# A change to a kernel

A Trainium2 kernel in raw Bass. Each change is traced through the code before it is run; then its result is given, and at the end why.

## The inputs

From the reference program:

~~~python
kernel_name = 'mk_macaron_d1_jaxref_r8_06abbe'
_drawn_inputs = setup_inputs
def setup_inputs(seed: int=0):
    np.random.seed(seed)
    _w = jnp.asarray
    def _L0_attn_setup():
        import jax, jax.numpy as jnp
        import numpy as np
        EMBED = 128
        HEADS = 16
        key = jax.random.key(seed)
        ks = jax.random.split(key, 6)
        N, S = (1, 512)
        half = EMBED // 2
        x = jax.random.normal(ks[0], (N, S, EMBED), dtype=jnp.float32)
        Wq = jax.random.normal(ks[1], (half, half), dtype=jnp.float32) * 0.02
        Wk = jax.random.normal(ks[2], (half, half), dtype=jnp.float32) * 0.02
        Wv = jax.random.normal(ks[3], (half, half), dtype=jnp.float32) * 0.02
        Wo = jax.random.normal(ks[4], (EMBED, half), dtype=jnp.float32) * 0.02
        bo = jnp.zeros((EMBED,), dtype=jnp.float32)
        return {'x': x, 'Wq': Wq, 'Wk': Wk, 'Wv': Wv, 'Wo': Wo, 'bo': bo}
    _L0_attn_in = _L0_attn_setup()
    def _L0_ffn_setup():
        import jax, jax.numpy as jnp
        import numpy as np
        E, TOP_K, D, H = (8, 2, 128, 256)
        B, S = (2, 256)
        key = jax.random.key(seed)
        ks = jax.random.split(key, 10)
        s = 0.02
        return {'x': jax.random.normal(ks[0], (B, S, D), dtype=jnp.float32), 'gate_w': jax.random.normal(ks[1], (E, D), dtype=jnp.float32) * s, 'gate_b': jnp.zeros((E,), dtype=jnp.float32), 'w0': jax.random.normal(ks[2], (E, H, D), dtype=jnp.float32) * s, 'b0': jnp.zeros((E, H), dtype=jnp.float32), 'w1': jax.random.normal(ks[3], (E, H, D), dtype=jnp.float32) * s, 'b1': jnp.zeros((E, H), dtype=jnp.float32), 'w2': jax.random.normal(ks[4], (E, D, H), dtype=jnp.float32) * s, 'b2': jnp.zeros((E, D), dtype=jnp.float32)}
    _L0_ffn_in = _L0_ffn_setup()
    _d = {'L0_attn_x': _L0_attn_in['x'], 'L0_attn_Wq': _L0_attn_in['Wq'], 'L0_attn_Wk': _L0_attn_in['Wk'], 'L0_attn_Wv': _L0_attn_in['Wv'], 'L0_attn_Wo': _L0_attn_in['Wo'], 'L0_attn_bo': _L0_attn_in['bo'], 'L0_ffn_gate_w': _L0_ffn_in['gate_w'], 'L0_ffn_gate_b': _L0_ffn_in['gate_b'], 'L0_ffn_w0': _L0_ffn_in['w0'], 'L0_ffn_b0': _L0_ffn_in['b0'], 'L0_ffn_w1': _L0_ffn_in['w1'], 'L0_ffn_b1': _L0_ffn_in['b1'], 'L0_ffn_w2': _L0_ffn_in['w2'], 'L0_ffn_b2': _L0_ffn_in['b2']}
    _x0 = _d['L0_attn_x']
    _d['L0_attn_x'] = jax.random.normal(jax.random.fold_in(jax.random.key(seed), 1), (16, 256, 128), dtype=_x0.dtype)
    del _x0
    return _d
def setup_inputs(seed=0):
    import zlib
    import numpy as np
    out = dict(_drawn_inputs(seed))
    spreads = {'L0_attn_bo': (0.0, 0.1),
     'L0_ffn_gate_b': (0.0, 0.1),
     'L0_ffn_b0': (0.0, 0.8),
     'L0_ffn_b1': (0.0, 0.8),
     'L0_ffn_b2': (0.0, 0.1)}
    factors = {'L0_attn_Wq': 8.0,
     'L0_attn_Wk': 8.0,
     'L0_attn_Wv': 8.0,
     'L0_attn_Wo': 8.0,
     'L0_ffn_w0': 8.0,
     'L0_ffn_w1': 8.0,
     'L0_ffn_w2': 7.903}
    for name, (base, spread) in spreads.items():
        noise = np.random.default_rng([zlib.crc32(name.encode()), seed]).standard_normal(out[name].shape)
        drawn = base * np.exp(spread * noise) if base else spread * noise
        out[name] = jnp.asarray(drawn.astype(out[name].dtype))
    for name, factor in factors.items():
        out[name] = (out[name] * factor).astype(out[name].dtype)
    return out
~~~

## The kernel

This version passes the check below. Parts that the changes do not touch are left out, as marked.

~~~python
from contextlib import ExitStack
import concourse.bass as bass
from concourse import mybir
ALU = mybir.AluOpType
ACT = mybir.ActivationFunctionType
AX = mybir.AxisListType
F32 = mybir.dt.float32
F32R = mybir.dt.float32r
BF16 = mybir.dt.bfloat16
U32 = mybir.dt.uint32
I32 = mybir.dt.int32
P = 128
NB, S = 16, 256
TOKENS = NB * S
TILES = TOKENS // P
E, HID = 8, 256
CH = HID // P
UNITS = E * CH
T = 512
TG = T // P
GROUPS = TOKENS // T
NH, DH, HALF = 16, 4, 64
EPS = 1e-5
SLOTS = 256
REGION = TOKENS + SLOTS
LISTED = (2 * TOKENS + E * (SLOTS - 1)) // SLOTS
SPARE = LISTED - 2 * TOKENS // SLOTS
ROWS = E * REGION + SPARE * SLOTS
LIMITS = TOKENS // SLOTS
W1H, W1L, W0H, W0L, W2H, W2L = (i * HID for i in range(6))
WCOLS = 6 * HID
B1, B0, B2, BCOLS = 0, CH, 2 * CH, 2 * CH + 1
def wait(eng, sem, value):
    if value > 0:
        eng.wait_ge(sem, value)
def macaron(nc, x, gate_wT, gate_b, w0T, b0T, w1T, b1T, w2T, b2, wqT, wkT, wvT, woT, bo, out):
    x_dram = x.rearrange("b (p j) d -> p b j d", j=2)
    out_dram = out.rearrange("b (p j) d -> p b j d", j=2)
    kq_dram = nc.dram_tensor("kq_pieces", [NB, 4, 2, HALF, S], BF16)
    x_rows = nc.dram_tensor("x_rows", [ROWS, P], F32)
    y_rows = nc.dram_tensor("y_rows", [LISTED * SLOTS, P], F32)
    with ExitStack() as ctx:
        def sb(name, shape, dt=F32):
            return ctx.enter_context(nc.sbuf_tensor(name, shape, dt))
# ... lines 45 to 47 left out
        before = sb("before", [P, P], BF16)
# ... lines 49 to 61 left out
        ps = ctx.enter_context(nc.psum_tensor("ps", [P, 8, T], F32))
# ... lines 63 to 66 left out
        blocks = experts(nc, ctx, route, const, w_table, b_table, ps, x_rows, y_rows)
# ... lines 68 to 75 left out
def router(nc, c, xs, const, ps, x_rows):
    BANKS = ((6, 7), (2,))
    RX = 4
    def sb(n, shape, dt=F32):
        return c.enter_context(nc.sbuf_tensor(f"route_{n}", shape, dt))
    def sem(n):
        return c.enter_context(nc.semaphore(f"route_{n}"))
# ... lines 83 to 95 left out
    over, blocks = sb("over", [P, E, LIMITS]), sb("blocks", [P, E])
# ... lines 97 to 114 left out
    def bank(g):
        banks = BANKS[g // GROUPS]
        return banks[g % len(banks)]
    def tile(g, t):
        return g % GROUPS * TG + t
    def begin(dve, turn):
        wait(dve, pos_ready, GROUPS * turn)
        nc.vector.memset(run[:, 0, :], 0.0).then_inc(run_ready, 1)
    def dve_stats(dve, g):
        wait(dve, rstd_done, g - 1)
        for t in range(TG):
            i = nc.vector.bn_stats(stats[:, t, :], xs[:, tile(g, t), :])
        i.then_inc(bn_done, 1)
        dve.wait_ge(bn_done, g + 1)
        nc.vector.memset(spare[:, 0:1], 0.0)
        for t in range(TG):
            i = nc.vector.bn_aggr(mv[:, g % 2, t, :], stats[:, t, :])
        i.then_inc(stats_ready, 1)
        dve.wait_ge(stats_ready, g + 1)
        nc.vector.tensor_scalar(vare[:, g % 2], mv[:, g % 2, :, 1], EPS, None, ALU.add).then_inc(vare_ready, 1)
    def pool_rstd(pool, g):
        pool.wait_ge(vare_ready, g + 1)
        wait(pool, xn_ready, g - 1)
        nc.gpsimd.tensor_tensor(rstd[:, g % 2], vare[:, g % 2], const["neg_half"][:], ALU.pow).then_inc(rstd_done, 1)
    def dve_norm(dve, g):
        dve.wait_ge(rstd_done, g + 1)
        wait(dve, xT_ready, g - RX + 1)
        wait(dve, sent[g % RX], 16 * 2 * TG * (g // RX))
        for t in range(TG):
            i = nc.vector.tensor_scalar(xn[:, g % RX, t, :], xs[:, tile(g, t), :], mv[:, g % 2, t, 0:1],
                                        rstd[:, g % 2, t:t + 1], ALU.subtract, ALU.mult)
        i.then_inc(xn_ready, 1)
    def pe_transpose(pe, g):
        pe.wait_ge(xn_ready, g + 1)
        wait(pe, prod_done, g - len(BANKS[g // GROUPS]) + 1)
        for t in range(TG):
            mm = pe.transpose(ps[:, bank(g), t * P:(t + 1) * P], xn[:, g % RX, t, :], const["ident"][:])
        mm.then_inc(xT_ready, 1)
    def act_hi(act, g):
        act.wait_ge(xT_ready, g + 1)
        wait(act, logits_ready, g)
        nc.scalar.activation(x_hi[:], ps[:, bank(g), :], ACT.Copy).then_inc(xhi_done, 1)
    def dve_lo(dve, g):
        dve.wait_ge(xhi_done, g + 1)
        nc.vector.tensor_tensor(x_lo[:], ps[:, bank(g), :], x_hi[:].bitcast(F32), ALU.subtract).then_inc(xsplit_ready, 1)
    def pe_logits(pe, g):
        pe.wait_ge(xsplit_ready, g + 1)
        for t in range(TG):
            o = ps[:, bank(g), t * 2 * E:(t + 1) * 2 * E]
            pe.matmul(o, x_hi[:, t * P:(t + 1) * P], const["gw_hl"][:], start=True, stop=False)
            mm = pe.matmul(o, x_lo[:, t * P:(t + 1) * P], const["gw_h0"][:], start=False, stop=True)
        mm.then_inc(logits_ready, 1)
# ... lines 167 to 186 left out
    def act_tanh(act, g):
        act.wait_ge(diff_ready, g + 1)
        wait(act, w12_done, g)
        nc.scalar.activation(th[:], diff[:], ACT.Tanh, scale=0.5).then_inc(tanh_ready, 1)
    def dve_weights(dve, g):
        dve.wait_ge(tanh_ready, g + 1)
        cols = slice(g * TG, (g + 1) * TG)
        nc.vector.tensor_scalar(w12[:, 0, cols], th[:], 0.25, 0.25, ALU.mult, ALU.add)
        nc.vector.tensor_scalar(w12[:, 1, cols], th[:], -0.25, 0.25, ALU.mult, ALU.add).then_inc(w12_done, 1)
    def dve_pick(dve, g):
        dve.wait_ge(topf_done, g + 1)
        choice = top_f[:].rearrange("p t r -> p r t").unsqueeze(3).broadcast_to([P, 2, TG, E])
        nc.vector.tensor_tensor(pick[:, g % GROUPS], const["iota"].unsqueeze(1).unsqueeze(1).broadcast_to([P, 2, TG, E]), choice,
                                ALU.is_equal).then_inc(match_done, 1)
        dve.wait_ge(match_done, g + 1)
        wait(dve, pos_ready, g)
        nc.vector.tensor_tensor(hot[:], pick[:, g % GROUPS, 0], pick[:, g % GROUPS, 1], ALU.add).then_inc(hot_ready, 1)
        dve.wait_ge(hot_ready, g + 1)
        nc.vector.tensor_reduce(gained[:], hot[:].rearrange("p t e -> p e t"), AX.X, ALU.add).then_inc(gained_done, 1)
        dve.wait_ge(gained_done, g + 1)
        nc.vector.tensor_tensor(run[:, (g + 1) % 2], run[:, g % 2], gained[:], ALU.add).then_inc(run_ready, 1)
# ... lines 208 to 218 left out
        mm = pe.matmul(o, const["ones"][:], run[:, g % 2].unsqueeze(1).broadcast_to([P, TG, E]), start=False, stop=True)
        mm.then_inc(pos_ready, 1)
    def dve_positions(dve, g):
        dve.wait_ge(pos_ready, g + 1)
        o = ps[:, bank(g), 64:64 + TG * E].rearrange("p (t e) -> p t e", e=E)
        nc.vector.tensor_tensor(prod[:], pick[:, g % GROUPS], o.unsqueeze(1).broadcast_to([P, 2, TG, E]), ALU.mult).then_inc(prod_done, 1)
        dve.wait_ge(prod_done, g + 1)
        nc.vector.tensor_reduce(place[:], prod[:], AX.X, ALU.add).then_inc(place_done, 1)
        dve.wait_ge(place_done, g + 1)
        nc.vector.scalar_tensor_tensor(out=rows[:, :, g * TG:(g + 1) * TG], in0=top_f[:].rearrange("p t r -> p r t"),
                                       scalar=float(REGION), in1=place[:], op0=ALU.mult, op1=ALU.add).then_inc(rows_ready, 1)
    def pool_send(pool, g, ts=range(TG)):
        pool.wait_ge(rows_ready, g + 1)
        for t in ts:
            for r in range(2):
                to = bass.IndirectOffsetOnAxis(ap=rows[:, r, g * TG + t:g * TG + t + 1], axis=0)
                nc.gpsimd.indirect_dma_start(out=x_rows[:, :], out_offset=to, in_=xn[:, g % RX, t, :],
                                             in_offset=None).then_inc(sent[g % RX], 16)
    def all_sent(eng, turn):
        for i in range(RX):
            eng.wait_ge(sent[i], 16 * 2 * TG * len(range(i, GROUPS * (turn + 1), RX)))
    def dve_list(dve, turn):
# ... lines 241 to 244 left out
        nc.vector.tensor_tensor(over[:], total.unsqueeze(2).broadcast_to([P, E, LIMITS]),
                                const["limit"].unsqueeze(1).broadcast_to([P, E, LIMITS]), ALU.is_gt).then_inc(list_step, 1)
        dve.wait_ge(list_step, done + 1)
        nc.vector.tensor_reduce(blocks[:], over[:], AX.X, ALU.add).then_inc(list_step, 1)
        dve.wait_ge(list_step, done + 2)
        nc.vector.tensor_tensor(summed[:], blocks[:].unsqueeze(1).broadcast_to([P, E, E]),
                                const["upto"].rearrange("p (a b) -> p a b", b=E), ALU.mult).then_inc(list_step, 1)
        nc.vector.tensor_scalar(skip[:], blocks[:], -float(SLOTS), float(REGION), ALU.mult, ALU.add).then_inc(list_step, 1)
        dve.wait_ge(list_step, done + 4)
        nc.vector.tensor_reduce(ends[:], summed[:], AX.X, ALU.add).then_inc(list_step, 1)
# ... lines 255 to 269 left out
    def dve_find(dve, turn):
        dve.wait_ge(list_step, 11 * (turn + 1))
        nc.vector.tensor_tensor(gaps[:], pick[:].rearrange("p g r t e -> p (g r t) e"),
                                gap[:].unsqueeze(1).broadcast_to([P, GROUPS * 2 * TG, E]), ALU.mult).then_inc(find_step, 1)
        dve.wait_ge(find_step, 2 * turn + 1)
        nc.vector.tensor_reduce(moved[:], gaps[:], AX.X, ALU.add).then_inc(find_step, 1)
        dve.wait_ge(find_step, 2 * turn + 2)
        own = rows[:, :, turn * TILES:(turn + 1) * TILES].rearrange("p r (g t) -> p g r t", t=TG)
        nc.vector.tensor_tensor(y_at[:, turn], own, moved[:].rearrange("p (g r t) -> p g r t", r=2, t=TG),
                                ALU.subtract).then_inc(found, 1)
    def y_offset(turn, tile, r):
        g, t = divmod(tile, TG)
        return bass.IndirectOffsetOnAxis(ap=y_at[:, turn, g, r, t:t + 1], axis=0)
# ... lines 283 to 287 left out
def experts(nc, c, route, const, w_table, b_table, ps, x_rows, y_rows):
    XR, WR, AR, YR = 4, 4, 3, 3
    H1, H0, XT, Y, YT = (0, 1), (2, 3), 4, 5, 6
    AHEAD, Y_LAG, ROW_LAG = 2, 2, 3
    def sem(n):
        return c.enter_context(nc.semaphore(f"experts_{n}"))
# ... lines 294 to 300 left out
    def allocate(late, turn):
        def sb(n, shape, dt=F32):
            m[n] = late.enter_context(nc.sbuf_tensor(f"experts{turn}_{n}", shape, dt))
# ... lines 304 to 314 left out
    def steps(turn, before, after):
        own = range(turn * LISTED, (turn + 1) * LISTED)
        return range(own.start - before, own.stop + after), own
    def pe_x(pe, j):
        pe.wait_ge(x_in[j % XR], 16 * (j // XR + 1))
        wait(pe, xlo_done, j)
        for i in range(2):
            mm = pe.transpose(ps[:, XT, i * P:(i + 1) * P], m["x"][:, j % XR, i, :], const["ident"][:])
        mm.then_inc(xT_ready, 1)
# ... lines 324 to 336 left out
    def pe_second(pe, j):
        pe.wait_ge(hi_done, j + 1)
        wait(pe, y_copied, j)
        w, o = m["w"][:, j % WR], ps[:, Y, 0:SLOTS]
        for k in range(CH):
            hi = m["act_hi"][:, j % AR, k]
            pe.matmul(o, w[:, W2H + k * P:W2H + (k + 1) * P], hi, start=(k == 0), stop=False)
            pe.matmul(o, w[:, W2L + k * P:W2L + (k + 1) * P], hi, start=False, stop=False)
        pe.wait_ge(lo_done, j + 1)
        for k in range(CH):
            mm = pe.matmul(o, w[:, W2H + k * P:W2H + (k + 1) * P], m["act_lo"][:, j % AR, k], start=False, stop=(k == CH - 1))
        mm.then_inc(y_ready, 1)
    def pe_rows(pe, j):
        pe.wait_ge(y_copied, j + 1)
        wait(pe, rows_done, j)
        for i in range(2):
            mm = pe.transpose(ps[:, YT, i * P:(i + 1) * P], m["y"][:, j % 2, i * P:(i + 1) * P], const["ident"][:])
        mm.then_inc(yT_ready, 1)
    def pe(pe, turn):
        js, own = steps(turn, AHEAD, ROW_LAG)
        for j in js:
            if j in own:
                pe_first(pe, j)
            if j + AHEAD in own:
                pe_x(pe, j + AHEAD)
            if j - Y_LAG in own:
                pe_second(pe, j - Y_LAG)
            if j - ROW_LAG in own:
                pe_rows(pe, j - ROW_LAG)
    def act_silu(act, j, k):
        act.wait_ge(h1_ready, j + 1)
        wait(act, act_done, CH * (j - 1))
        nc.scalar.activation(m["silu"][:, j % 2, k], ps[:, H1[j % 2], k * SLOTS:(k + 1) * SLOTS], ACT.Silu,
                             bias=m["b"][:, j % WR, B1 + k:B1 + k + 1]).then_inc(silu_done, 1)
    def act_xhi(act, j):
        act.wait_ge(xT_ready, j + 1)
        wait(act, h0_ready, j - 1)
        nc.scalar.activation(m["x_hi"][:, j % 2, :], ps[:, XT, 0:SLOTS], ACT.Copy).then_inc(xhi_done, 1)
    def act_hi(act, j):
        act.wait_ge(act_done, CH * (j + 1))
        wait(act, y_ready, j - AR + 1)
        nc.scalar.activation(m["act_hi"][:, j % AR].rearrange("p k t -> p (k t)"),
                             m["act"][:, j % 2].rearrange("p k t -> p (k t)"), ACT.Copy).then_inc(hi_done, 1)
    def act_y(act, j):
        act.wait_ge(y_ready, j + 1)
        wait(act, yT_ready, j - 1)
        nc.scalar.activation(m["y"][:, j % 2, :], ps[:, Y, 0:SLOTS], ACT.Identity,
                             bias=m["b"][:, j % WR, B2:B2 + 1]).then_inc(y_copied, 1)
    def act(act, turn):
        js, own = steps(turn, AHEAD, Y_LAG)
        for j in js:
            if j in own:
                for k in range(CH):
                    act_silu(act, j, k)
            if j + AHEAD in own:
                act_xhi(act, j + AHEAD)
            if j in own:
                act_hi(act, j)
            if j - Y_LAG in own:
                act_y(act, j - Y_LAG)
    def dve_act(dve, j, k):
        dve.wait_ge(h0_ready, j + 1)
        dve.wait_ge(silu_done, CH * j + k + 1)
        wait(dve, lo_done, j - 1)
        nc.vector.scalar_tensor_tensor(out=m["act"][:, j % 2, k], in0=ps[:, H0[j % 2], k * SLOTS:(k + 1) * SLOTS],
                                       scalar=m["b"][:, j % WR, B0 + k:B0 + k + 1], in1=m["silu"][:, j % 2, k],
                                       op0=ALU.add, op1=ALU.mult).then_inc(act_done, 1)
    def dve_xlo(dve, j):
        dve.wait_ge(xhi_done, j + 1)
        nc.vector.tensor_tensor(m["x_lo"][:, j % 2, :], ps[:, XT, 0:SLOTS], m["x_hi"][:, j % 2, :].bitcast(F32),
                                ALU.subtract).then_inc(xlo_done, 1)
    def dve_lo(dve, j):
        dve.wait_ge(hi_done, j + 1)
        wait(dve, y_ready, j - AR + 1)
        nc.vector.tensor_tensor(m["act_lo"][:, j % AR], m["act"][:, j % 2], m["act_hi"][:, j % AR].bitcast(F32),
                                ALU.subtract).then_inc(lo_done, 1)
    def dve_rows(dve, j):
        dve.wait_ge(yT_ready, j + 1)
        wait(dve, y_out[j % YR], 16 * (j // YR))
        nc.vector.tensor_copy(m["y_tokens"][:, j % YR], ps[:, YT, 0:SLOTS].rearrange("p (i d) -> p i d", d=P)).then_inc(rows_done, 1)
    def dve(dve, turn):
        js, own = steps(turn, AHEAD, ROW_LAG)
        for j in js:
            if j in own:
                for k in range(CH):
                    dve_act(dve, j, k)
            if j + AHEAD in own:
                dve_xlo(dve, j + AHEAD)
            if j - ROW_LAG in own:
                dve_rows(dve, j - ROW_LAG)
            if j in own:
                dve_lo(dve, j)
    def pool(pool, turn):
        pool.wait_ge(route["list_ready"], 3 * (turn + 1))
        js, own = steps(turn, 0, 0)
        for j in js:
            i = j - own.start
            e = pool.value_load(route["listed"][i:i + 1, turn, 1:2], min_val=0, max_val=E - 1)
            wait(pool, y_copied, j - WR + 1)
            nc.gpsimd.tensor_copy(m["w"][:, j % WR], w_table[:, bass.ds(e, 1), :].rearrange("p a w -> p (a w)")).then_inc(w_ready, 1)
            nc.gpsimd.tensor_copy(m["b"][:, j % WR], b_table[:, bass.ds(e, 1), :].rearrange("p a w -> p (a w)")).then_inc(w_ready, 1)
    def sp(sp, turn):
# ... lines 439 to 446 left out
        for j in js:
# ... lines 448 to 453 left out
            if n in own:
                sp.wait_ge(rows_done, n + 1)
                i = n - own.start
                sp.dma_start(y_rows[i * SLOTS:(i + 1) * SLOTS, :].rearrange("(p i) d -> p i d", i=2), m["y_tokens"][:, n % YR]).then_inc(y_out[n % YR], 16)
    def all_out(eng, turn):
        for i in range(YR):
            eng.wait_ge(y_out[i], 16 * len(range(i, LISTED * (turn + 1), YR)))
    return dict(allocate=allocate, pe=pe, act=act, dve=dve, pool=pool, sp=sp, all_out=all_out)
def attention(nc, c, xs, ident, identb, wqk_hi, wqk_lo, wv_hi, wv_lo, wo_hi, wo_lo, bo_sb,
              neg_half, kq_dram, ps, route, blocks, y_rows):
    NJ = 4
    HG = NH // NJ
    KP, KM = 24, 27
    SCALE = float(P // NH) ** -0.5
    UR = NH
    SBK, O, MISC_A, MISC_B = (3, 4), 5, 6, 7
    SA = (0, 1) * 8
    def sb(n, shape, dt=F32):
        return c.enter_context(nc.sbuf_tensor(f"attn_{n}", shape, dt))
    def sem(n):
        return c.enter_context(nc.semaphore(f"attn_{n}"))
    YG = 4
    qa, ka, va = [], [], []
    ones_rows = sb("ones_rows", [3, S], BF16)
    stats, mv = sb("stats", [P, 2, 6]), sb("mv", [P, 2, 2])
    vare, rstd = sb("vare", [P, 2]), sb("rstd", [P, 2])
    xn = sb("xn", [P, 2, 2, HALF])
    xT = sb("xT", [P, S], F32R)
    kqp = sb("kqp", [P, 3, S], BF16)
    rem = sb("rem", [P, S])
    spare = sb("spare", [P, 1])
    yg = pt = nm = nmr = mp = mT = oT = rsum = otok = osp = oTs = None
    mp_zero, zeros_out, slot0_zeroed = sem("mp_zero"), sem("zeros_out"), sem("slot0_zeroed")
    zeroed, ones_made, ones_in, v_init = sem("zeroed"), sem("ones_made"), sem("ones_in"), sem("v_init")
    bn_done, stats_ready, rstd_done, xn_ready = sem("bn_done"), sem("stats_ready"), sem("rstd_done"), sem("xn_ready")
    vare_ready = sem("vare_ready")
    xT_ready, xhi_done, xT_split = sem("xT_ready"), sem("xhi_done"), sem("xT_split")
    proj_ready, p0_done, v_copied = sem("proj_ready"), sem("p0_done"), sem("v_copied")
    rem_done, p1_done, pieces_ready = sem("rem_done"), sem("p1_done"), sem("pieces_ready")
    pieces_out, ops_in = sem("pieces_out"), sem("ops_in")
    rows_ready, max_done = sem("rows_ready"), sem("max_done")
    m0_done, mr_done, m1_done, m_ready = sem("m0_done"), sem("mr_done"), sem("m1_done"), sem("m_ready")
    mT_ready, mT_copied, m_in = sem("mT_ready"), sem("mT_copied"), sem("m_in")
    cols_ready, exp_done, pv_done = sem("cols_ready"), sem("exp_done"), sem("pv_done")
    oT_copied, otok_ready, recip_done, norm_done = sem("oT_copied"), sem("otok_ready"), sem("recip_done"), sem("norm_done")
    ohi_done, osp_ready, oTs_ready, oTs_copied = sem("ohi_done"), sem("osp_ready"), sem("oTs_ready"), sem("oTs_copied")
    y_ready, x_updated, bias_added = sem("y_ready"), sem("x_updated"), sem("bias_added")
    gathered, scaled = [sem(f"gathered{i}") for i in range(YG)], sem("scaled")
    summed, combined = sem("summed"), sem("combined")
    def first(v, n=1):
        return v < n
    def valid(b):
        return 0 <= b < NB
    def run_steps(eng, step):
        for s in range(NB + 3):
            step(eng, s, s % 4)
    AT = dict(project=3, xT=8, mT=2, otok1=6, oTs=10, out=12, otok0=11, values3=1, values0=5)
    BATCH = dict(project=1, xT=2, mT=-1, otok1=-3, oTs=-3, out=-3, otok0=-2)
    def misc_uses(s, bank):
        uses = []
        for name in ("project", "xT", "otok0") if bank == MISC_A else ("mT", "otok1", "oTs", "out"):
            b = s + BATCH[name]
            semaphore = dict(project=rem_done, xT=xT_split, otok0=norm_done, mT=mT_copied, otok1=norm_done,
                             oTs=oTs_copied, out=x_updated)[name]
            value = dict(otok0=2 * b + 1, otok1=2 * b + 2).get(name, b + 1)
            uses.append((name, b, semaphore, value))
        return [u for u in uses if valid(u[1])]
    def misc_free(eng, b, bank, name):
        s = b - BATCH[name]
        before = misc_uses(s - 1, bank)
        uses = before + misc_uses(s, bank)
        at = len(before) + [u[0] for u in misc_uses(s, bank)].index(name)
        if at:
            _, _, semaphore, value = uses[at - 1]
            wait(eng, semaphore, value)
    ROUTE = 5
    def turn(s, k):
        g, odd = divmod(s - ROUTE, 2)
        return (g, odd * UR + k) if 0 <= g < GROUPS - 1 else (g, None)
    def pe_cols(pe, b, sl, h):
        n = NH * b + h
        if h == 0:
            wait(pe, m_in, 48 * (b + 1))
        if not first(n, 2):
            wait(pe, exp_done, n - 1)
        for kc in range(2):
            mm = pe.matmul(ps[:, SBK[h % 2], kc * S:(kc + 1) * S], ka[sl][:, h, kc * P:(kc + 1) * P],
                           qa[sl][:, h, :], start=True, stop=True)
        mm.then_inc(cols_ready, 1)
    def pe_rows(pe, b, sl, k):
        pair, qc = divmod(k, 2)
        if k == 0:
            wait(pe, ops_in, 16 * 6 * (b + 1))
            if first(b, 4):
                wait(pe, ones_in, 16 * (b + 1))
        ago = (SA[:k][::-1] + SA[::-1]).index(SA[k]) + 1
        n = UR * b + k
        if not first(n, ago):
            wait(pe, max_done, n - ago + 1)
        for j in range(2):
            h = 2 * pair + j
            mm = pe.matmul(ps[:, SA[k], j * S:(j + 1) * S],
                           qa[sl][:, h, qc * P:(qc + 1) * P], ka[sl][:, h, :], start=True, stop=True)
        mm.then_inc(rows_ready, 1)
    def pe_values(pe, b, sl, g):
        if g == 0:
            wait(pe, v_copied, b + 1)
        wait(pe, exp_done, NH * b + NJ * (g + 1))
        if g % 2 == 0 and not first(HG * b + g, 2):
            wait(pe, oT_copied, 2 * b + g // 2)
        for kc in range(2):
            for j in range(NJ):
                mm = pe.matmul(ps[32 * j:32 * j + 32, O, (g % 2) * S:(g % 2 + 1) * S],
                               va[sl][:, kc, NJ * g + j, :], pt[:, g % 2, j, kc * S:(kc + 1) * S],
                               start=(kc == 0), stop=(kc == 1), tile_position=(0, 32 * j))
        mm.then_inc(pv_done, 1)
    def pe_xT(pe, b):
        wait(pe, xn_ready, b + 1)
        misc_free(pe, b, MISC_A, "xT")
        for j in range(2):
            mm = pe.transpose(ps[:, MISC_A, j * P:(j + 1) * P], xn[:, j].rearrange("p a d -> p (a d)"), ident[:])
        mm.then_inc(xT_ready, 1)
    def pe_mT(pe, b):
        wait(pe, m_ready, b + 1)
        misc_free(pe, b, MISC_B, "mT")
        for qc in range(2):
            mm = pe.transpose(ps[:, MISC_B, qc * HALF:(qc + 1) * HALF].bitcast(BF16),
                              mp[:, qc].rearrange("p a h -> p (a h)"), identb[:])
        mm.then_inc(mT_ready, 1)
    def pe_project(pe, b):
        wait(pe, xT_split, b + 1)
        misc_free(pe, b, MISC_A, "project")
        pe.matmul(ps[:, MISC_A, 0:S], wqk_hi[:], xT[:], start=True, stop=False, skip_group_check=True)
        pe.matmul(ps[:, MISC_A, 0:S], wqk_lo[:], xT[:], start=False, stop=True, skip_group_check=True)
        for j in range(2):
            o = ps[:, MISC_A, S + j * HALF:S + (j + 1) * HALF]
            pe.matmul(o, xT[:, j * P:(j + 1) * P], wv_hi[:], start=False, stop=False, skip_group_check=True)
            mm = pe.matmul(o, xT[:, j * P:(j + 1) * P], wv_lo[:], start=False, stop=True, skip_group_check=True)
        mm.then_inc(proj_ready, 1)
    MISC_OTOK = (MISC_A, MISC_B)
    def pe_otok(pe, b, pair):
        wait(pe, oT_copied, 2 * b + pair + 1)
        misc_free(pe, b, MISC_OTOK[pair], f"otok{pair}")
        for g in range(2):
            for qc in range(2):
                mm = pe.transpose(ps[:, MISC_OTOK[pair], (2 * qc + g) * P:(2 * qc + g + 1) * P],
                                  oT[:, g * S + qc * P:g * S + (qc + 1) * P], ident[:])
        mm.then_inc(otok_ready, 1)
    def pe_oTs(pe, b):
        wait(pe, osp_ready, b + 1)
        misc_free(pe, b, MISC_B, "oTs")
        for qc in range(2):
            mm = pe.transpose(ps[:, MISC_B, qc * P:(qc + 1) * P], osp[:, qc].rearrange("p a d -> p (a d)"), ident[:])
        mm.then_inc(oTs_ready, 1)
    def pe_out(pe, b):
        wait(pe, oTs_copied, b + 1)
        misc_free(pe, b, MISC_B, "out")
        for qc in range(2):
            o = ps[:, MISC_B, qc * P:(qc + 1) * P]
            pe.matmul(o, oTs[:, qc * P:(qc + 1) * P], wo_hi[:], start=True, stop=False)
            mm = pe.matmul(o, oTs[:, qc * P:(qc + 1) * P], wo_lo[:], start=False, stop=True)
        mm.then_inc(y_ready, 1)
    def pe_step(pe, s, sl):
        for k in range(UR):
            if valid(s - 2):
                pe_cols(pe, s - 2, (sl - 2) % 4, k)
            if k == AT["project"] and valid(s + 1):
                pe_project(pe, s + 1)
# ... lines 622 to 633 left out
            if valid(s):
                pe_rows(pe, s, sl, k)
            if k == AT["values3"] and valid(s - 3):
                pe_values(pe, s - 3, (sl - 3) % 4, 3)
            if k - AT["values0"] in (0, NJ, 2 * NJ) and valid(s - 2):
                pe_values(pe, s - 2, (sl - 2) % 4, (k - AT["values0"]) // NJ)
# ... lines 640 to 646 left out
    def act_exp(act, b, h):
        g, j = divmod(h, NJ)
        if j == 0 and not first(HG * b + g, 2):
            wait(act, pv_done, HG * b + g - 1)
        wait(act, cols_ready, NH * b + h + 1)
        nc.scalar.activation(pt[:, g % 2, j, :], ps[:, SBK[h % 2], :], ACT.Exp, scale=SCALE).then_inc(exp_done, 1)
    def act_xhi(act, b):
        wait(act, xT_ready, b + 1)
        if not first(b):
            wait(act, proj_ready, b)
        nc.scalar.activation(xT[:], ps[:, MISC_A, 0:S], ACT.Copy).then_inc(xhi_done, 1)
    def act_mT(act, b):
        wait(act, mT_ready, b + 1)
        if not first(b):
            wait(act, m_in, 48 * b)
        nc.scalar.activation(mT[:], ps[0:3 * NH, MISC_B, 0:P].bitcast(BF16), ACT.Copy).then_inc(mT_copied, 1)
    def act_project(act, b, sl):
        wait(act, proj_ready, b + 1)
        if not first(b):
            wait(act, pieces_out, 16 * b)
        nc.scalar.activation(kqp[:, 0, :], ps[:, MISC_A, 0:S], ACT.Copy).then_inc(p0_done, 1)
        if not first(b, 4):
            wait(act, pv_done, HG * (b - 3))
        else:
            wait(act, v_init, 2 * b + 2)
        nc.scalar.activation(va[sl][:, :, :, 0:DH],
                             ps[:, MISC_A, S:S + 2 * HALF].rearrange("p (c h d) -> p c h d", c=2, d=DH),
                             ACT.Copy).then_inc(v_copied, 1)
    def act_oT(act, b, pair):
        wait(act, pv_done, HG * b + 2 * pair + 2)
        if not first(2 * b + pair):
            wait(act, otok_ready, 2 * b + pair)
        nc.scalar.activation(oT[:], ps[:, O, :], ACT.Copy).then_inc(oT_copied, 1)
    def act_oTs(act, b):
        wait(act, oTs_ready, b + 1)
        if not first(b):
            wait(act, y_ready, b)
        nc.scalar.activation(oTs[:], ps[:, MISC_B, 0:S], ACT.Copy).then_inc(oTs_copied, 1)
    def act_piece1(act, b):
        wait(act, rem_done, b + 1)
        nc.scalar.activation(kqp[:, 1, :], rem[:], ACT.Copy).then_inc(p1_done, 1)
    def act_step(act, s, sl):
        for k in range(UR):
            if k == 2 and valid(s - 3):
# ... lines 691 to 695 left out
            if k == 3 and valid(s + 1):
                act_project(act, s + 1, (sl + 1) % 4)
            if k == 3 and valid(s - 1):
                act_mT(act, s - 1)
# ... lines 700 to 710 left out
    def tiles(b):
        return xs[:, 2 * b:2 * b + 2, :]
    def pool_gather(pool, b, t):
        if b == t == 0:
            blocks["all_out"](pool, 0)
            pool.wait_ge(route["found"], 1)
        wait(pool, combined, b - YG + 1)
        for r in range(2):
            nc.gpsimd.indirect_dma_start(out=yg[:, b % YG, t, r, :], out_offset=None, in_=y_rows[:, :],
                                         in_offset=route["y_offset"](0, 2 * b + t, r)).then_inc(gathered[b % YG], 16)
    def pool_combine(pool, b):
        y = yg[:, b % YG]
        pool.wait_ge(gathered[b % YG], 16 * 4 * (b // YG + 1))
        w = route["w12"][:, :, 2 * b:2 * b + 2].rearrange("p r t -> p t r").unsqueeze(3).broadcast_to([P, 2, 2, P])
        nc.gpsimd.tensor_tensor(y, y, w, ALU.mult).then_inc(scaled, 1)
        pool.wait_ge(scaled, b + 1)
        nc.gpsimd.tensor_tensor(y[:, :, 0], y[:, :, 0], y[:, :, 1], ALU.add).then_inc(summed, 1)
        pool.wait_ge(summed, b + 1)
        nc.gpsimd.tensor_tensor(tiles(b), tiles(b), y[:, :, 0], ALU.add).then_inc(combined, 1)
    def pool_rstd(pool, b):
        pool.wait_ge(vare_ready, b + 1)
        nc.gpsimd.tensor_tensor(rstd[:], vare[:], neg_half[:, 0:2], ALU.pow).then_inc(rstd_done, 1)
    def pool_bias(pool, b):
        wait(pool, xn_ready, b + 1)
        nc.gpsimd.tensor_tensor(tiles(b), tiles(b), bo_sb[:].unsqueeze(1).broadcast_to([P, 2, P]),
                                ALU.add).then_inc(bias_added, 1)
    def pool_olow(pool, b):
        wait(pool, ohi_done, b + 1)
        if not first(b):
            wait(pool, oTs_ready, b)
        nc.gpsimd.tensor_tensor(osp[:, :, 1, :], otok[:], osp[:, :, 0, :], ALU.subtract).then_inc(osp_ready, 1)
    def pool_piece2(pool, b):
        wait(pool, p1_done, b + 1)
        nc.gpsimd.tensor_tensor(kqp[:, 2, :], rem[:], kqp[:, 1, :], ALU.subtract).then_inc(pieces_ready, 1)
    def pool_values_init(pool, i):
        pool.memset(va[i][:], 0.0).then_inc(v_init, 1)
        pool.wait_ge(v_init, 2 * i + 1)
        pool.memset(va[i][:, :, :, DH:DH + 1], 1.0).then_inc(v_init, 1)
    def pool_slot_init(pool, i):
        pool.memset(qa[i].bitcast(U32), 0).then_inc(zeroed, 1)
        pool.memset(ka[i].bitcast(U32), 0).then_inc(zeroed, 1)
        pool_values_init(pool, i)
    def pool_step(pool, s, sl):
        if valid(s + 4):
            pool_gather(pool, s + 4, 0)
        g, u = turn(s, 0)
        if u == 0:
            route["pool_rstd"](pool, GROUPS + g)
        if valid(s + 2):
            pool_rstd(pool, s + 2)
        if valid(s + 1):
            pool_piece2(pool, s + 1)
        if valid(s + 4):
            pool_gather(pool, s + 4, 1)
        if first(s, 2):
            pool_slot_init(pool, s + 2)
        if valid(s - 3):
            pool_olow(pool, s - 3)
        if valid(s + 2):
            pool_bias(pool, s + 2)
        if valid(s + 3):
            pool_combine(pool, s + 3)
        if u == 0 and g > 0:
            route["pool_send"](pool, GROUPS + g - 1, range(TG // 2, TG))
        if u == UR:
            route["pool_send"](pool, GROUPS + g, range(TG // 2))
    def dve_route_stats(dve, g):
        dve.wait_ge(x_updated, 2 * g + 2)
        if g == 0:
            route["begin"](dve, 1)
        route["dve_stats"](dve, GROUPS + g)
    def dve_stats(dve, b):
        dve.wait_ge(combined, b + 1)
        if not first(b):
            wait(dve, xn_ready, b)
        for j in range(2):
            i = nc.vector.bn_stats(stats[:, j, :], xs[:, 2 * b + j, :])
        i.then_inc(bn_done, 1)
        wait(dve, bn_done, b + 1)
        nc.vector.memset(spare[:], 0.0)
        for j in range(2):
            i = nc.vector.bn_aggr(mv[:, j, :], stats[:, j, :])
        i.then_inc(stats_ready, 1)
        dve.wait_ge(stats_ready, b + 1)
        nc.vector.tensor_scalar(vare[:], mv[:, :, 1], EPS, None, ALU.add).then_inc(vare_ready, 1)
    def dve_norm(dve, b):
        dve.wait_ge(rstd_done, b + 1)
        if not first(b):
            wait(dve, xT_ready, b)
        for j in range(2):
            i = nc.vector.tensor_scalar(xn[:, j], xs[:, 2 * b + j, 0:HALF].unsqueeze(1).broadcast_to([P, 2, HALF]),
                                        mv[:, j, 0:1], rstd[:, j:j + 1], ALU.subtract, ALU.mult)
        i.then_inc(xn_ready, 1)
    def dve_xlo(dve, b):
        wait(dve, xhi_done, b + 1)
        nc.vector.tensor_tensor(xT[HALF:P, :], ps[HALF:P, MISC_A, 0:S], xT[HALF:P, :].bitcast(F32),
                                ALU.subtract).then_inc(xT_split, 1)
    def dve_rem(dve, b):
        wait(dve, v_copied, b + 1)
        if not first(b):
            wait(dve, pieces_ready, b)
        nc.vector.tensor_tensor(rem[:], ps[:, MISC_A, 0:S], kqp[:, 0, :], ALU.subtract).then_inc(rem_done, 1)
    def dve_max(dve, b, k):
        pair, qc = divmod(k, 2)
        wait(dve, rows_ready, UR * b + k + 1)
        if k == 0 and first(b):
            dve.wait_ge(mp_zero, 1)
        elif k == 0:
            wait(dve, m_ready, b)
        nc.vector.tensor_reduce(nm[:, qc, 2 * pair:2 * pair + 2],
                                ps[:, SA[k], :].rearrange("p (j t) -> p j t", t=S),
                                AX.X, ALU.max, negate=True).then_inc(max_done, 1)
    def dve_m(dve, b):
        wait(dve, max_done, UR * (b + 1))
        if not first(b):
            wait(dve, mT_ready, b)
        nc.vector.tensor_copy(mp[:, :, 0, :], nm[:]).then_inc(m0_done, 1)
        wait(dve, m0_done, b + 1)
        nc.vector.tensor_tensor(nmr[:], nm[:], mp[:, :, 0, :], ALU.subtract).then_inc(mr_done, 1)
        wait(dve, mr_done, b + 1)
        nc.vector.tensor_copy(mp[:, :, 1, :], nmr[:]).then_inc(m1_done, 1)
        wait(dve, m1_done, b + 1)
        nc.vector.tensor_tensor(mp[:, :, 2, :], nmr[:], mp[:, :, 1, :], ALU.subtract).then_inc(m_ready, 1)
    def dve_otok(dve, b, pair):
# ... lines 835 to 843 left out
        nc.vector.tensor_tensor(
            otok[:, :, pair * 32:pair * 32 + 32].rearrange("p c (h d) -> p c h d", d=DH), o[:, :, :, 0:DH],
            rsum[:].rearrange("p c g j -> p c (g j)").unsqueeze(3).broadcast_to([P, 2, 2 * NJ, DH]),
            ALU.mult).then_inc(norm_done, 1)
    def dve_ohi(dve, b):
        wait(dve, norm_done, 2 * b + 2)
        if not first(b):
            wait(dve, oTs_ready, b)
        nc.vector.tensor_copy(osp[:, :, 0, :].bitcast(F32R), otok[:]).then_inc(ohi_done, 1)
    def dve_residual(dve, b):
        wait(dve, y_ready, b + 1)
        wait(dve, bias_added, b + 1)
        t = tiles(b)
        nc.vector.tensor_tensor(t, t, ps[:, MISC_B, 0:S].rearrange("p (t d) -> p t d", d=P), ALU.add).then_inc(x_updated, 1)
    def dve_step(dve, s, sl):
        for k in range(UR):
            if k == 4 and valid(s + 1):
# ... lines 861 to 875 left out
                dve_otok(dve, s - 2, 0)
            if k == UR - 1 and valid(s):
                dve_m(dve, s)
            g, u = turn(s, k)
            if u == 0:
                dve_route_stats(dve, g)
            if u == 4:
                route["dve_norm"](dve, GROUPS + g)
            if u == 9:
                route["dve_lo"](dve, GROUPS + g)
            if u == 13:
                route["dve_top"](dve, GROUPS + g)
            if u == UR:
                route["dve_pick"](dve, GROUPS + g)
                route["dve_weights"](dve, GROUPS + g)
            if u == UR + 4:
                route["dve_positions"](dve, GROUPS + g)
    def sp_constant_rows(sp, i):
        if i == 0:
            sp.wait_ge(slot0_zeroed, 2)
        else:
            sp.wait_ge(zeroed, 2 * i)
        sp.dma_start(ka[i][KP:KM], ones_rows[:].unsqueeze(1).broadcast_to([3, NH, S])).then_inc(ones_in, 16)
    def sp_pieces(sp, b):
        if b == 0:
            sp_constant_rows(sp, 0)
        wait(sp, pieces_ready, b + 1)
        sp.dma_start(kq_dram[b, 0:3].rearrange("a i c t -> (i c) a t"), kqp[:]).then_inc(pieces_out, 16)
    def sp_operands(sp, b, sl):
        if first(b, 4):
            if b:
                sp_constant_rows(sp, b)
        else:
            wait(sp, cols_ready, NH * (b - 3))
        wait(sp, pieces_out, 16 * (b + 1))
        kq = kq_dram[b].rearrange("a i (d h) t -> a i d (h t)", d=DH)
        kv, qv = (t[sl].rearrange("p h t -> p (h t)") for t in (ka, qa))
        r = 0
        for n in (3, 2, 1):
            sp.dma_start(kv[r:r + n * DH, :], kq[0:n, 0]).then_inc(ops_in, 16)
            r += n * DH
        r = 0
        for piece, n in enumerate((3, 2)):
            sp.dma_start(qv[r:r + n * DH, :], kq[piece, 1].unsqueeze(0).broadcast_to([n, DH, NH * S])).then_inc(ops_in, 16)
            r += n * DH
        rows = kq_dram[b].rearrange("a i (d h) t -> (a i d) (h t)", d=DH)
        sp.dma_start(qv[r:KM, :], rows[5 * DH:5 * DH + KM - r]).then_inc(ops_in, 16)
    def sp_max(sp, b, sl):
        wait(sp, mT_copied, b + 1)
        for i in range(3):
            sp.dma_start(qa[sl][KP + i:KP + i + 1], mT[NH * i:NH * i + NH, :]).then_inc(m_in, 16)
    def sp_step(sp, s, sl):
        if valid(s - 1):
            sp_max(sp, s - 1, (sl - 1) % 4)
        if valid(s + 1):
            sp_pieces(sp, s + 1)
            sp_operands(sp, s + 1, (sl + 1) % 4)
    def pe_before(pe):
        pe_xT(pe, 0)
        pe_project(pe, 0)
        pe_xT(pe, 1)
    def act_before(act):
        act_xhi(act, 0)
        act_project(act, 0, 0)
        act_piece1(act, 0)
        act_xhi(act, 1)
    def dve_before(dve):
        dve.memset(qa[0].bitcast(U32), 0).then_inc(slot0_zeroed, 1)
        dve.memset(ka[0].bitcast(U32), 0).then_inc(slot0_zeroed, 1)
        dve.memset(ones_rows[:], 1.0).then_inc(ones_made, 1)
        dve.memset(mp[:], 0.0).then_inc(mp_zero, 1)
        dve_stats(dve, 0)
        dve_norm(dve, 0)
        dve_xlo(dve, 0)
        dve_stats(dve, 1)
        dve_rem(dve, 0)
        dve_norm(dve, 1)
        dve_xlo(dve, 1)
    def pool_before(pool):
        pool_values_init(pool, 0)
        for b in range(2):
            for t in range(2):
                pool_gather(pool, b, t)
        pool_combine(pool, 0)
        pool_rstd(pool, 0)
        pool_gather(pool, 2, 0)
        pool_gather(pool, 2, 1)
        pool_combine(pool, 1)
        pool_rstd(pool, 1)
        pool_piece2(pool, 0)
        pool_bias(pool, 0)
        pool_bias(pool, 1)
        pool_gather(pool, 3, 0)
        pool_gather(pool, 3, 1)
        pool_combine(pool, 2)
        pool_slot_init(pool, 1)
    def sp_before(sp):
        sp.wait_ge(slot0_zeroed, 2)
        zero_rows = kq_dram[:, 3, 0].rearrange("b (d h) t -> b d (h t)", d=DH)[:, 0:KM - KP]
        sp.dma_start(zero_rows.rearrange("b d n -> d b n"), qa[0][0:(KM - KP)].rearrange("p h t -> p (h t)").unsqueeze(1).broadcast_to([KM - KP, NB, NH * S])).then_inc(zeros_out, 16)
        sp.wait_ge(zeros_out, 16)
        sp.wait_ge(ones_made, 1)
        sp_step(sp, -1, 3)
    LAST = 2 * GROUPS - 1
    def run():
        nonlocal yg, pt, nm, nmr, mp, mT, oT, rsum, otok, osp, oTs
        with ExitStack() as late:
            def sb(n, shape, dt=F32):
                return late.enter_context(nc.sbuf_tensor(f"attn_{n}", shape, dt))
            for i in range(4):
                qa.append(sb(f"qa{i}", [P, NH, S], BF16)[:])
                ka.append(sb(f"ka{i}", [P, NH, S], BF16)[:])
                va.append(sb(f"va{i}", [P, 2, NH, 32]))
            pt = sb("pt", [P, 2, NJ, 2 * S])
            nm = sb("nm", [P, 2, NH])
            nmr = sb("nmr", [P, 2, NH])
            mp = sb("mp", [P, 2, 8, NH], BF16)
            mT = sb("mT", [3 * NH, S], BF16)
            oT = sb("oT", [P, 2 * S])
            rsum = sb("rsum", [P, 2, 2, NJ])
# ... lines 996 to 1001 left out
            def _(pe):
                pe_before(pe)
                run_steps(pe, pe_step)
                route["pe_transpose"](pe, LAST)
                route["pe_logits"](pe, LAST)
                route["pe_positions"](pe, LAST)
            @block.scalar
            def _(act):
                act_before(act)
                run_steps(act, act_step)
                route["act_hi"](act, LAST)
                route["act_tanh"](act, LAST)
            @block.gpsimd
            def _(pool):
                pool_before(pool)
                run_steps(pool, pool_step)
                route["pool_rstd"](pool, LAST)
                route["pool_send"](pool, LAST - 1, range(TG // 2, TG))
                route["pool_send"](pool, LAST)
            @block.vector
            def _(dve):
                dve_before(dve)
                run_steps(dve, dve_step)
                dve_route_stats(dve, GROUPS - 1)
                route["dve_norm"](dve, LAST)
                route["dve_lo"](dve, LAST)
                route["dve_top"](dve, LAST)
                route["dve_pick"](dve, LAST)
                route["dve_weights"](dve, LAST)
                route["dve_positions"](dve, LAST)
                route["dve_list"](dve, 1)
            @block.sync
            def _(sp):
                sp_before(sp)
                for s in range(NB + 3):
                    sp_step(sp, s, s % 4)
    return dict(run=run)
def first_ffn(nc, c, xs, x_dram, const, numbers_i, numbers, identb, w_table, b_table, dram, attn_weights, x_rows,
              route, blocks):
    wqk_hi, wqk_lo, wv_hi, wv_lo, wo_hi, wo_lo, bo_sb = attn_weights
    ident, gw_hl, gw_h0, zeros = const["ident"], const["gw_hl"], const["gw_h0"], const["zeros"]
    PIECE = E // 2
    with ExitStack() as late:
        def sb(name, shape, dt=F32):
            return late.enter_context(nc.sbuf_tensor(f"first_{name}", shape, dt))
        def sem(name):
            return c.enter_context(nc.semaphore(f"first_{name}"))
# ... lines 1049 to 1052 left out
        before_f, ones_f = sb("before_f", [P, P]), sb("ones_f", [P, P])
        blocks["allocate"](late, 0)
        x_loaded = [sem(f"x{g}_loaded") for g in range(GROUPS)]
        gate_loaded, b_loaded, attn_loaded = sem("gate_loaded"), sem("b_loaded"), sem("attn_loaded")
# ... lines 1057 to 1059 left out
        copies_done, upto_done, zeros_made, zeros_out = sem("copies_done"), sem("upto_done"), sem("zeros_made"), sem("zeros_out")
# ... lines 1061 to 1070 left out
        def act_split(act, i):
            raw, hi, _, loaded, count = parts[i]
            act.wait_ge(loaded, count)
            nc.scalar.activation(hi, raw, ACT.Copy).then_inc(hi_done, 1)
        def dve_split(dve, i):
            raw, hi, lo, _, _ = parts[i]
            dve.wait_ge(hi_done, i + 1)
            nc.vector.tensor_tensor(lo, raw, hi.bitcast(F32), ALU.subtract).then_inc(lo_done, 1)
        def split(g):
            return range(len(parts))[g - 1:g] if g < GROUPS - 1 else range(GROUPS - 2, len(parts))
        def x_group(g):
            return xs[:, g * TG:(g + 1) * TG, :].rearrange("p (b j) d -> p b j d", j=2)
# ... lines 1083 to 1164 left out
            nc.vector.tensor_copy(const["before"][:], before_f[:]).then_inc(copies_done, 1)
# ... lines 1166 to 1193 left out
        def _(sp):
# ... lines 1195 to 1211 left out
            sp.dma_start(x_rows[E * REGION:ROWS, :].rearrange("(s p i) d -> p s (i d)", p=P, i=2),
                         zeros[:].unsqueeze(1).broadcast_to([P, SPARE, 2 * P])).then_inc(zeros_out, 16)
            sp.wait_ge(zeros_out, 16)
            blocks["sp"](sp, 0)
def second_ffn(nc, c, xs, out_dram, y_rows, route, blocks):
    with ExitStack() as late:
        y = late.enter_context(nc.sbuf_tensor("second_y", [P, TILES, 2, P], F32))
        gathered = [c.enter_context(nc.semaphore(f"second_gathered{g}")) for g in range(GROUPS)]
        half_done = c.enter_context(nc.semaphore("second_half_done"))
        x_done = c.enter_context(nc.semaphore("second_x_done"))
        stored = c.enter_context(nc.semaphore("second_stored"))
# ... lines 1223 to 1225 left out
        def _(pe):
            blocks["pe"](pe, 1)
        @block.scalar
        def _(act):
            blocks["act"](act, 1)
        @block.gpsimd
        def _(pool):
            blocks["pool"](pool, 1)
            blocks["all_out"](pool, 1)
            pool.wait_ge(route["found"], 2)
            for b in range(NB):
                for t in range(2):
                    for r in range(2):
                        tile = 2 * b + t
                        nc.gpsimd.indirect_dma_start(out=y[:, tile, r, :], out_offset=None, in_=y_rows[:, :],
                                                     in_offset=route["y_offset"](1, tile, r)).then_inc(gathered[b // 2], 16)
# ... lines 1242 to 1256 left out
        def _(sp):
            blocks["sp"](sp, 1)
            for b in range(NB):
                sp.wait_ge(x_done, b + 1)
                sp.dma_start(out_dram[:, b], xs[:, 2 * b:2 * b + 2, :]).then_inc(stored, 16)
            sp.wait_ge(stored, 16 * NB)
def kernel(L0_attn_x, L0_attn_Wq, L0_attn_Wk, L0_attn_Wv, L0_attn_Wo, L0_attn_bo, L0_ffn_gate_w,
           L0_ffn_gate_b, L0_ffn_w0, L0_ffn_b0, L0_ffn_w1, L0_ffn_b1, L0_ffn_w2, L0_ffn_b2):
# ... lines 1265 to 1268 left out
    def np32(a):
        return np.asarray(a)
    def head_minor(w):
        return np32(w).reshape(NH, DH, HALF).transpose(1, 0, 2).reshape(HALF, HALF)
# ... lines 1273 to 1290 left out
    aps = {k: nc.dram_tensor(k, v.shape, F32, kind="ExternalInput").ap() for k, v in arrays.items()}
    out = nc.dram_tensor("out", (NB, S, P), F32, kind="ExternalOutput").ap()
# ... lines 1293 to 1296 left out
~~~

## The check

Each version is built for the chip and then run in the instruction-level simulator with its race detector on. The run must end, and the outputs must be finite and agree with the reference within bounds. A version can fail by a data race, a semaphore race, a deadlock, NaN or inf, wrong values, a read of memory that it has not written, or a refusal by the build. The simulator fills memory that was never written with NaN and refuses most reads of bytes that still belong to an earlier tile.

## Change 1, to the kernel above

~~~diff
--- before.py
+++ after.py
@@ -483,8 +483,8 @@
     rem = sb("rem", [P, S])
     spare = sb("spare", [P, 1])
     yg = pt = nm = nmr = mp = mT = oT = rsum = otok = osp = oTs = None
-    mp_zero, zeros_out, slot0_zeroed = sem("mp_zero"), sem("zeros_out"), sem("slot0_zeroed")
-    zeroed, ones_made, ones_in, v_init = sem("zeroed"), sem("ones_made"), sem("ones_in"), sem("v_init")
+    mp_zero, zeros_out, rows_zeroed = sem("mp_zero"), sem("zeros_out"), sem("rows_zeroed")
+    ones_made, ones_in, v_init = sem("ones_made"), sem("ones_in"), sem("v_init")
     bn_done, stats_ready, rstd_done, xn_ready = sem("bn_done"), sem("stats_ready"), sem("rstd_done"), sem("xn_ready")
     vare_ready = sem("vare_ready")
     xT_ready, xhi_done, xT_split = sem("xT_ready"), sem("xhi_done"), sem("xT_split")
@@ -537,8 +537,8 @@
         if not first(n, 2):
             wait(pe, exp_done, n - 1)
         for kc in range(2):
-            mm = pe.matmul(ps[:, SBK[h % 2], kc * S:(kc + 1) * S], ka[sl][:, h, kc * P:(kc + 1) * P],
-                           qa[sl][:, h, :], start=True, stop=True)
+            mm = pe.matmul(ps[:, SBK[h % 2], kc * S:(kc + 1) * S], ka[sl][0:KM, h, kc * P:(kc + 1) * P],
+                           qa[sl][0:KM, h, :], start=True, stop=True)
         mm.then_inc(cols_ready, 1)
     def pe_rows(pe, b, sl, k):
         pair, qc = divmod(k, 2)
@@ -553,7 +553,7 @@
         for j in range(2):
             h = 2 * pair + j
             mm = pe.matmul(ps[:, SA[k], j * S:(j + 1) * S],
-                           qa[sl][:, h, qc * P:(qc + 1) * P], ka[sl][:, h, :], start=True, stop=True)
+                           qa[sl][0:KM, h, qc * P:(qc + 1) * P], ka[sl][0:KM, h, :], start=True, stop=True)
         mm.then_inc(rows_ready, 1)
     def pe_values(pe, b, sl, g):
         if g == 0:
@@ -746,10 +746,6 @@
         pool.memset(va[i][:], 0.0).then_inc(v_init, 1)
         pool.wait_ge(v_init, 2 * i + 1)
         pool.memset(va[i][:, :, :, DH:DH + 1], 1.0).then_inc(v_init, 1)
-    def pool_slot_init(pool, i):
-        pool.memset(qa[i].bitcast(U32), 0).then_inc(zeroed, 1)
-        pool.memset(ka[i].bitcast(U32), 0).then_inc(zeroed, 1)
-        pool_values_init(pool, i)
     def pool_step(pool, s, sl):
         if valid(s + 4):
             pool_gather(pool, s + 4, 0)
@@ -763,7 +759,7 @@
         if valid(s + 4):
             pool_gather(pool, s + 4, 1)
         if first(s, 2):
-            pool_slot_init(pool, s + 2)
+            pool_values_init(pool, s + 2)
         if valid(s - 3):
             pool_olow(pool, s - 3)
         if valid(s + 2):
@@ -891,10 +887,6 @@
             if u == UR + 4:
                 route["dve_positions"](dve, GROUPS + g)
     def sp_constant_rows(sp, i):
-        if i == 0:
-            sp.wait_ge(slot0_zeroed, 2)
-        else:
-            sp.wait_ge(zeroed, 2 * i)
         sp.dma_start(ka[i][KP:KM], ones_rows[:].unsqueeze(1).broadcast_to([3, NH, S])).then_inc(ones_in, 16)
     def sp_pieces(sp, b):
         if b == 0:
@@ -940,8 +932,8 @@
         act_piece1(act, 0)
         act_xhi(act, 1)
     def dve_before(dve):
-        dve.memset(qa[0].bitcast(U32), 0).then_inc(slot0_zeroed, 1)
-        dve.memset(ka[0].bitcast(U32), 0).then_inc(slot0_zeroed, 1)
+        blocks["all_out"](dve, 0)
+        dve.memset(pt[0:KM - KP, 0], 0.0).then_inc(rows_zeroed, 1)
         dve.memset(ones_rows[:], 1.0).then_inc(ones_made, 1)
         dve.memset(mp[:], 0.0).then_inc(mp_zero, 1)
         dve_stats(dve, 0)
@@ -968,11 +960,11 @@
         pool_gather(pool, 3, 0)
         pool_gather(pool, 3, 1)
         pool_combine(pool, 2)
-        pool_slot_init(pool, 1)
+        pool_values_init(pool, 1)
     def sp_before(sp):
-        sp.wait_ge(slot0_zeroed, 2)
+        sp.wait_ge(rows_zeroed, 1)
         zero_rows = kq_dram[:, 3, 0].rearrange("b (d h) t -> b d (h t)", d=DH)[:, 0:KM - KP]
-        sp.dma_start(zero_rows.rearrange("b d n -> d b n"), qa[0][0:(KM - KP)].rearrange("p h t -> p (h t)").unsqueeze(1).broadcast_to([KM - KP, NB, NH * S])).then_inc(zeros_out, 16)
+        sp.dma_start(zero_rows.rearrange("b d n -> d b n"), pt[0:KM - KP, 0].rearrange("p j t -> p (j t)").bitcast(BF16).unsqueeze(1).broadcast_to([KM - KP, NB, NH * S])).then_inc(zeros_out, 16)
         sp.wait_ge(zeros_out, 16)
         sp.wait_ge(ones_made, 1)
         sp_step(sp, -1, 3)
~~~

### Trace

1. The hunks in diff order:
 - Semaphores: `slot0_zeroed` and `zeroed` go; `rows_zeroed` is new.
 - `pe_cols`: both operands narrow from 128 partitions to `0:KM` = 0:27. Output banks are 3 and 4.
 - `pe_rows`: the same narrowing. Output banks are 0 and 1.
 - `pool_slot_init` goes, with its zeroing of `qa[i]` and `ka[i]`; `pool_values_init` is called directly in `pool_step` and `pool_before`.
 - `sp_constant_rows` loses both waits.
 - `dve_before`: the two memsets of slot 0 go; `all_out(dve, 0)` and a memset of `pt[0:3, 0]` come in.
 - `sp_before`: waits on `rows_zeroed`, and the zero DMA reads `pt` instead of `qa[0]`.

2. Who writes rows 0:27 of `ka`? In `sp_operands`, n = 3, 2, 1 with DH = 4 gives rows 0:12, 12:20 and 20:24. `sp_constant_rows` writes `ka[i][KP:KM]`, rows 24:27. That covers 27 rows exactly. Slots 0 to 3 each get their constant rows once, for b = 0..3, and later operand loads stop at row 24, so the ones stay.

3. Who writes rows 0:27 of `qa`? The pieces n = 3, 2 give 0:12 and 12:20. The last DMA writes `qv[20:27]` from flattened rows `5 * DH` = 20 up to 27 of "(a i d)". With i = 2 and d = 4, index 20..23 is a=2, i=1; index 24..26 is a=3, i=0, d=0..2. Those last three are the `zero_rows`. Thus `pe_rows` multiplies ones by zeros, and `sp_max` later puts the three maximum pieces in 24:27 for `pe_cols`. No row from 27 up is read in either matmul now, so the unwritten rows stay unread. The dropped products were zeros, so the sums are unchanged.

4. Is the matmul form legal? `ka[sl][0:KM, h, kc*P:(kc+1)*P]` is [27,128] and `qa[sl][0:KM, h, :]` is [27,256]; the output is [128,256], half a bank. Both operands start at partition 0 and contract over 27. All writers of banks 0, 1, 3 and 4 in this block's printed lines use this same row position, so writes from different row tiles into one bank, which the Trainium skill's PSUM page warns of, do not arise. K = 128 matmuls elsewhere in this block cover row group 0 also, and go to other banks.

5. Does the zero source have the right shape? `pt` is [P, 2, 4, 512] fp32. `pt[0:3, 0]` is [3,4,512]; the rearrange gives a contiguous [3,2048]; `bitcast(BF16)` gives [3,4096]. NH * S = 4096. After unsqueeze and broadcast it is [3,16,4096], and the destination "d b n" is the same. fp32 0.0 is all-zero bits, thus two bf16 zeros. The whole source is written by the memset under the same index, and `run` assigns `pt` before the block's engine programs are built.

6. Is the memset ordered with the DMA? `.then_inc(rows_zeroed, 1)` is on the memset, `sp.wait_ge(rows_zeroed, 1)` stands before the DMA. Its only incrementer fires once. Closed.

7. Can `act_exp` overwrite `pt` while the zero DMA reads it? The first exp (b=0, h=0) waits `cols_ready` 1. `pe_cols` h=0 waits `m_in` 48 first. SP issues those three DMAs in `sp_max(0)`, after `sp.wait_ge(zeros_out, 16)` in its own program. The full 16 means that all data moved. The chain zeros_out, m_in, cols_ready, exp orders both the DMA's read and the DVE memset before the exp.

8. Why could `pt` meet older bytes? It lies in memory reused from the first FFN, where `m["y_tokens"]` may still be read by output DMAs. `all_out(dve, 0)` waits, with LISTED = 10232 // 256 = 39 and YR = 3, for 16 * 13 = 208 on each `y_out`. That is the total of turn 0, so no partial mixture of two DMAs can meet it. Each output needs `rows_done`, which needs `yT_ready`, `y_copied` and the matmuls before, so the other engines' reads of the expert buffers are behind it also. The line closes the reuse of `pt`.

9. Could that wait hang? All 39 outputs are issued by `blocks["sp"](sp, 0)` in the preceding block and depend on nothing in attention. Turn 1's increments come from a later block, after this DVE program. `pool_gather` holds the same value at b = t = 0. No cycle.

10. What now protects the first write of `ka` and `qa`? Slot 0: `sp_constant_rows(0)` is called in `sp_step(sp, -1, 3)`, after SP has waited on `rows_zeroed`, which the DVE increments after `all_out`. Slots 1..3 are written later on the same SP program. So the DMA writes into reused memory follow the old readers. There is no memset left to race with them, so the removed `zeroed` waits have no partner. `ones_made` 1 is still waited before `sp_step`, which covers the source rows.

11. Did `zeroed` separate two DMAs on `ones_in`? With both in flight, `ones_in` >= 16 could be met by a mixture. Take b = 1: SP issues it after `pieces_ready` 2. That needs `pe_project(1)`, done in step 0 at k = 3, while `pe_rows(0, k=0)` has already waited `ones_in` 16. Middle, b = 2: `pieces_ready` 3 needs `pe_project(2)` in step 1, after `pe_rows(1, 0)` waited 32. Last, b = 3: after 48 likewise. The visible chain orders each increment after the preceding wait, without `zeroed`.

12. `v_init` counts: slot 0 gives 1, 2; slot 1 in `pool_before` gives 3, 4 with `wait_ge(v_init, 3)`; slots 2 and 3 in steps 0 and 1 give 6 and 8. `act_project` waits 2b + 2 = 2, 4, 6, 8. Unchanged, though Pool arrives sooner. Pool's first gather waits `all_out` before slot 1 is touched; slot 0's initialisation keeps its place.

13. Slot reuse: at b = 4 `sp_operands` waits `cols_ready` 16, all heads of batch 0; at b = 15 it waits 192, batch 11 in slot 3. Both use `NH * (b - 3)`, untouched. `pe_rows` of those batches comes earlier on PE.

14. Left-out parts of `pe_step`, `act_step`, `dve_step` and `run` could not be checked for a leftover use of the old semaphores; the printed lines have none. Growth in space is nil, since no buffer is added.

15. Weighing: no fault remains on the printed lines. The riskiest new access is the DVE memset and DMA read of `pt[0:3, 0]` in reused memory. `blocks["all_out"](dve, 0)` closes its beginning, and `sp.wait_ge(zeros_out, 16)` followed by the `m_in` chain closes its end. The forecast is that the version passes.

Verdict before the run: it passes the check (chance of passing: 91 in 100).

### Result

The version passed the check.

## Why change 1 passed

A near version failed with a data race:

~~~text
RaceCondition: Single-core race (core 0)
WRITE(attn_pt) without proper synchronization with prior op READ(experts0_y_tokens) that updates experts_y_out0 to 208, but this WRITE only waited on experts_y_out0 >= 192. The prior op is SDMA packets on HWDGE queue of SP (qSPDynamicHW) engines 0,1,2,3,4,5,6,7,8,9,10,11,12,13,14,15 (#109 on engine 0).
Prior Instruction I-5298 :  SP DMACopy wait:S[experts_rows_done]>=37 out=[dt.float32@y_rows_set+1179648:[[256, 128], [1, 256]]] in=[dt.float32@experts0_y_tokens_set:[[768, 128], [1, 256]]] queue=qSPDynamicHW mode=Copy oob_is_err=True cce_op=AluOpType.bypass single_packet=False ant_dge_precooked=True  update:S[experts_y_out0]+=16
[cut]
~~~

From that version to this one:

~~~diff
--- before.py
+++ after.py
@@ -933,4 +933,5 @@
         act_xhi(act, 1)
     def dve_before(dve):
+        blocks["all_out"](dve, 0)
         dve.memset(pt[0:KM - KP, 0], 0.0).then_inc(rows_zeroed, 1)
         dve.memset(ones_rows[:], 1.0).then_inc(ones_made, 1)
~~~

The most breakable place is the new early DVE write `dve.memset(pt[0:KM - KP, 0], 0.0)`. The near version lacks only `blocks["all_out"](dve, 0)`, and its message pairs WRITE(attn_pt) with READ(experts0_y_tokens), so `pt` reuses bytes of the expert output buffer. The blamed DMA waits `experts_rows_done` >= 37, hence n = 36; its offset 1179648 = 36 * 256 * 128 agrees. Slot 36 % 3 = 0 is used 13 times, so this read finishes at 208.

DVE's own last wait on that semaphore, in `dve_rows` at j = 36, is 16 * 12 = 192. That covers only the earlier reads of the slot. `all_out` adds the wait for 16 * 13 = 208 on all three semaphores. The deciding rule comes from the message: an engine's write over reused bytes must be ordered behind the last DMA read of the old bytes, here the one that brings `experts_y_out0` to 208.

Before the change, the printed first write of `pt` was `act_exp`, deep in the attention chain behind Pool's `all_out`; the DVE memsets went to `qa[0]` and `ka[0]`, whose placement is not printed. At the other end, `sp.wait_ge(zeros_out, 16)` precedes the `m_in` DMAs, so exp cannot overwrite the zeros early. Narrowing to `0:KM` is sound because rows 0 to 26 are all filled by DMA.

On a chip. No chip run of this version is shown, and a pass in the simulator leaves that open.

The trace in hindsight. The forecast was right. Step 8 decided it: it suspected older bytes of `m["y_tokens"]` under `pt`, counted LISTED = 10232 // 256 = 39 and 13 uses per semaphore, and closed the doubt with the wait for 208. The near version's message confirms both the overlap and the value. Steps 2, 3 and 11 recount correctly: 27 rows in each operand, and `ones_in` waits of 16, 32 and 48 ahead of the next increments. Step 14 left the unseen parts of the step functions and of `run` open; the pass settles that no use of a removed semaphore breaks the build or the run.

To carry over. When a change makes an engine write early into a buffer allocated over an earlier block's memory, check that this engine is ordered behind the last DMA read of the old bytes; a wait it made earlier for slot reuse can be one DMA short (192 against 208).
